# A change to a kernel

A Trainium2 kernel in raw Bass. Each change is traced through the code before it is run; then its result is given, and at the end why.

## The inputs

From the reference program:

~~~python
kernel_name = 'mk_recurrent_d2_jaxref_r8_5f2796'
~~~

The reference program's inputs, by name, type and shape:

~~~text
L0_attn_x: float32 [8, 512, 128]
L0_attn_down_w: float32 [128, 64]
L0_attn_down_b: float32 [64]
L0_attn_up_w: float32 [64, 128]
L0_attn_up_b: float32 [128]
L0_attn_norm1_w: float32 [64]
L0_attn_norm2_w: float32 [128]
L0_attn_qkv1_w: float32 [32, 96]
L0_attn_qkv1_b: float32 [96]
L0_attn_proj1_w: float32 [32, 32]
L0_attn_proj1_b: float32 [32]
L0_attn_rpb1: float32 [19, 8]
L0_attn_qkv2_w: float32 [32, 96]
L0_attn_qkv2_b: float32 [96]
L0_attn_proj2_w: float32 [32, 32]
L0_attn_proj2_b: float32 [32]
L0_attn_rpb2: float32 [39, 8]
L0_attn_ffn_w1: float32 [128, 256]
L0_attn_ffn_b1: float32 [256]
L0_attn_ffn_w2: float32 [256, 128]
L0_attn_ffn_b2: float32 [128]
L0_ffn_gate_w: float32 [8, 128]
L0_ffn_gate_b: float32 [8]
L0_ffn_w1: float32 [8, 256, 128]
L0_ffn_b1: float32 [8, 256]
L0_ffn_w3: float32 [8, 256, 128]
L0_ffn_b3: float32 [8, 256]
L0_ffn_w2: float32 [8, 128, 128]
L0_ffn_b2: float32 [8, 128]
L0_ffn_sw1: float32 [256, 128]
L0_ffn_sb1: float32 [256]
L0_ffn_sw3: float32 [256, 128]
L0_ffn_sb3: float32 [256]
L0_ffn_sw2: float32 [128, 128]
L0_ffn_sb2: float32 [128]
L1_attn_wq: float32 [128, 128]
L1_attn_wk: float32 [128, 128]
L1_attn_wv: float32 [128, 128]
L1_attn_wo: float32 [128, 128]
L1_attn_pope_bias: float32 [16, 8]
L1_ffn_ln_weight: float32 [128]
L1_ffn_router_w: float32 [128, 8]
L1_ffn_w1: float32 [8, 128, 352]
L1_ffn_w3: float32 [8, 128, 352]
L1_ffn_w2: float32 [8, 352, 128]
~~~

## The kernel

This version passes the check below. Parts that the changes do not touch are left out, as marked.

~~~python
from contextlib import ExitStack
import numpy as np
import concourse.bass as bass
from concourse import mybir
F32 = mybir.dt.float32
F32R = mybir.dt.float32r
I32 = mybir.dt.int32
ALU = mybir.AluOpType
ACT = mybir.ActivationFunctionType
AX = mybir.AxisListType
B, T, D = 8, 512, 128
NT = T // 128
TILES = B * NT
E = 8
WIN = (10, 20)
# ... lines 16 to 33 left out
BLK = 512
# ... lines 35 to 46 left out
MROW = 62
# ... lines 48 to 57 left out
def plan0(engine):
    out = []
    for s in range(B + 4):
        for what, b in (("stats", s), ("norm", s - 1), ("down", s - 2), ("raw", s - 3), ("squares", s - 3), ("xi", s - 4)):
            if 0 <= b < B:
                out.append((what, b))
    out.append(("ready",))
    period, step, start = (MOVED["plan"][w] for w in ("period", "step", "start"))
    moved, timed = MOVED.get(engine, {}), []
    def put(at, *items):
        for item in items:
            kind = item[0::2] if item[0] in ("window", "qk", "tail", "pair", "gate", "less", "even") else item[0]
            timed.append((at + moved.get(kind, 0), item))
# ... lines 71 to 81 left out
        for what, at in PIECE_AT.items():
# ... lines 83 to 90 left out
        at = start + step * k
# ... lines 92 to 100 left out
def plan1(engine):
# ... lines 102 to 105 left out
    def embed(at, b):
        for n, par in enumerate((2, 3, 0, 1)):
            put(at + n, ("qk", b, par), ("qkev", b, par))
        for n, which in enumerate((1, 0)):
            put(at + 4 + n, ("exp", b, which))
            put(at + 6 + n, ("ln", b, which))
        put(at + 8, ("mag", b))
        put(at + 10, ("hilo", b))
    for b in range(1, B):
        at = 1 if b == 1 else STEP1 * b - 1
# ... lines 116 to 120 left out
        put(at + 4, ("logits", b), ("logitsev", b), ("hout", b))
    for n in range(ROUTE_PARTS):
        put(ROUTE_AT + n, ("route", n))
    for n in range(2 * TILES):
        put(SEND_AT + n, ("send", n))
    embed(6, 1)
    put(5, ("v", 1), ("vev", 1))
    put(16, ("stack", 2))
    for b in range(2, B):
        embed(32 * b - 20, b)
        put(32 * b - 9, ("v", b), ("vev", b))
    for u in range(3, UNITS):
        put(16 * u - 9, ("stack", u))
    for u in range(UNITS):
        put(16 * u + 16, ("turn", u), ("minus", u))
        for g in range(2):
            at = LEAD + 16 * u + 9 + 8 * g
            put(at, ("oe", 2 * u + g))
            put(at + 1, ("oq", 2 * u + g), ("ot", 2 * u + g))
            if u % 2 and g:
                put(at + 3, ("out", u // 2), ("outev", u // 2))
                put(at + 5, ("wo", u // 2), ("woev", u // 2))
    for j in range(2):
        put(BLOCKS_AT - 9, ("up", j), ("w2", j))
    for j in range(2):
        put(BLOCKS_AT - 1, ("rows", j))
    for b in range(B - 1):
        at = max(BLOCKS_AT + 1 + 8 * b, LEAD + 32 * b + 41)
        put(at, ("get1", b))
        put(at + 5, ("sum1", b))
        put(at + 6, ("mix1", b))
# ... lines 152 to 158 stand in the diff
        n, items = f - LEAD, []
        if 2 * f < STEPS * UNITS:
            items += [("max", s // STEPS, s % STEPS) for s in (2 * f, 2 * f + 1)]
        if 0 <= n < 16 * UNITS:
            items.append(("scores", n // 16, n % 16))
        if n % 2 and 1 <= n // 2 <= 8 * UNITS:
            items.append(("pv", n // 2 - 1))
        for i, item in enumerate(items + slots[f]):
            kind = item[0] + "_first" if item[0] != "max" and f < BLOCKS_AT else item[0]
            timed.append((f + i / 64 + moved.get(kind, 0), item))
    timed += [(BLOCKS_AT - 0.005, item) for item in blocks_plan()]
    return out + [item for _, item in sorted(timed, key=lambda t: t[0])] + [("get1", B - 1), ("sum1", B - 1), ("mix1", B - 1)]
def blocks_plan():
    out = [("xs", 0), ("xrl", 0), ("rows", 2), ("xs", 1), ("xrl", 1), ("rows", 3)]
    for q in range(PARTS + 2):
        j, c = divmod(q, NCH)
        if q < PARTS:
            out += [("h1", q), ("h3", q), ("prod", q)]
            if c == NCH - 1 and j + 2 < NBLK:
                out.append(("up", j + 2))
        if q >= 2:
            out.append(("down", q - 2))
            if (q - 2) % NCH == NCH - 1:
                k = (q - 2) // NCH
                if k + 2 < NBLK:
                    out.append(("w2", k + 2))
                out.append(("yev", k))
                if k + 2 < NBLK:
                    out += [("xs", k + 2), ("xrl", k + 2)]
                if k + 4 < NBLK:
                    out.append(("rows", k + 4))
    return out
def turns0(plan):
    uses = []
    for what, *a in plan:
        if what == "norm":
            uses.append(("xnt", a[0]))
        elif (what, *a) == ("route", 4):
            uses.append(("prefix",))
        elif what == "sorted":
            uses.append(("xs", a[0]))
        elif what == "tail" and a[1] not in (2, 3):
            uses.append((("proj", "up", None, None, "h", "ffn1a", "ffn1b", "ffn2")[a[1]], a[0]))
    return {use: n for n, use in enumerate(uses)}
def turns1(plan):
    uses = []
    for what, *a in plan:
        if what == "norm":
            uses.append(("xnt", a[0]))
        elif (what, *a) == ("route", 4):
            uses.append(("prefix",))
        elif what == "out":
            uses.append(("ott", a[0]))
        elif what in ("logits", "qk", "v", "turn", "oq", "wo", "xs") and (what, a[0]) != ("qk", 0):
            uses.append((what, *a))
    return {use: n for n, use in enumerate(uses)}
SIGNALS = {
    "TensorE":
        "down gpair lpair y qkv S aux_full xit_tp "
        "qk_first one_full ms st pv hid1 hid3 y1",
    "ScalarE":
        "xi_sq qk_free init_a lexp qkv_sb wexp h3g h3l th sqs0 xit split_hi gth "
        "lexp1 xrh sexp soft ex oe th1 y1ev gth1 h hi_k0 hi mhi",
    "GpSimd":
        "prod rstd xi rstd0 x1_b split_lo pstep wsub weven wpv0 wpv1 rstd1 rat emb_k emb_q lo init_p",
# ... lines 224 to 236 stand in the diff
    with ctx:
        sem = {n: ctx.enter_context(nc.semaphore(n)) for n in " ".join(SIGNALS.values()).split()}
        def sb(name, shape, dt=F32, where=ctx):
            return where.enter_context(nc.sbuf_tensor(name, shape, dt))
        XS0D = nc.dram_tensor("XS0D", (SLOTS, D), F32, kind="Internal").ap()
        XS1D = nc.dram_tensor("XS1D", (SLOTS, D), F32, kind="Internal").ap()
        Y0D = nc.dram_tensor("Y0D", (SLOTS, D), F32, kind="Internal").ap()
        Y1D = nc.dram_tensor("Y1D", (SLOTS, D), F32, kind="Internal").ap()
        W1SD = nc.dram_tensor("W1SD", (E, 128, 4 * FF), F32, kind="Internal").ap()
        blocks = lambda d: d.rearrange("(j p t) d -> j p t d", p=128, t=NT)
        X = sb("X", [128, TILES, 128])
        XN = sb("XN", [128, TILES, 128])
        XNT = sb("XNT", [128, B, T])
        IDENT = sb("IDENT", [128, 128])
        ONES = sb("ONES", [128, 128])
        BELOW = sb("BELOW", [128, 128])
        COUNT = sb("COUNT", [128, E + NBLK])
        REV = sb("REV", [128, E])
        NHALF = sb("NHALF", [128, TILES])
        LNW = sb("LNW", [128, 1])
        ROUTW = sb("ROUTW", [128, E])
        WATT = sb("WATT", [128, 6, 128])
        TRIG = sb("TRIG", [128, 4, T])
        POPEB = sb("POPEB", [128, 2])
        PB = sb("PB", [128, 5, 2])
        STAT = sb("STAT", [128, 2, NT, 6])
        MV = sb("MV", [128, TILES, 2])
        VAR = sb("VAR", [128, TILES])
        SCALES = sb("SCALES", [128, 2, TILES])
# ... lines 266 to 329 left out
        QS = sb1("QS", [128, 3, 4, T], F32R)
        KS = sb1("KS", [128, 3, 4, T], F32R)
        V = sb1("V", [128, 2, NT, V_W])
        MAG = sb1("MAG", [128, 4, T])
        EH = sb1("EH", [128, 4, T])
# ... lines 335 to 338 left out
        OT = sb1("OT", [128, NT, 128])
# ... lines 340 to 342 left out
        YE1 = sb1("YE1", [128, 2, NT, 128])
        XS1 = sb1("XS1", [128, 2, NT, 128])
        W2 = sb1("W2", [128, 2, NCH, 128])
        with ExitStack() as early:
            YG = sb1("YG", [128, 2, 2, NT, 128], F32, early)
            X1N = sb1("X1N", [128, 2, NT, 128], F32, early)
            RT1 = sb1("RT1", [128, 10, TILES, E], F32, early)
            GS = sb1("GS", [128, T], F32, early)
        XRH = sb1("XRH", [128, 2, T], F32R)
        XRL = sb1("XRL", [128, 2, T], F32R)
        WH = sb1("WH", [128, 2, 4, FF], F32R)
        TH1 = sb1("TH1", [128, 2, T])
        SL = sb1("SL", [128, 2, T])
        YGF = A4[:, 0:2, :].rearrange("p k (t d) -> p k t d", t=NT)
        PS = ctx.enter_context(nc.psum_tensor("PS", [128, 8, 512], F32))
        first, second = plan0("PE"), plan1("PE")
        AUX, SHARED = turns0(first), turns1(second)
        begin = second.index(("h1", 0))
        end = second.index(("down", PARTS - 1))
        BEFORE = {w: sum(item[0] == w for item in second[:begin]) for w in ("max", "scores")}
        AFTER = {w: next(item for item in second[end:] if item[0] == w)[1:] for w in ("max", "scores")}
        ntok = lambda ap: ap.rearrange("p (t f) -> p t f", t=NT)
        tiles = lambda ap, b: ap[:, NT * b:NT * b + NT]
        shared = lambda b: XNT[:, b].rearrange("p (t d) -> p t d", t=NT)
        def bc(ap, shape, axis):
            return ap.unsqueeze(axis).to_broadcast(shape)
        def aux_filled(eng, *use):
            eng.wait_ge(sem["aux_full"], AUX[use] + 1)
            return PS[:, 7, :]
# ... lines 372 to 377 stand in the diff
            if b:
                eng.wait_ge(sem["hi"], 2 * b)
            else:
                eng.wait_ge(sem["hi_q0"], 1)
                eng.wait_ge(sem["hi_k0"], 1)
        def made(eng, what, b, each, done=None):
            n = (b if b < EARLY else b - EARLY) * each + (each if done is None else done)
            eng.wait_ge(sem[what + ("_v" if b < EARLY else "")], n)
        def window_rows(r, b):
            return (WD[:, b % 2, 0:2] if r else WD[:, b % 2, 2:3]).rearrange("p c (n k) -> p (c n) k", k=WIN[r])
        def products(eng, go, b, c):
            base = GROUPS * b
            if c == 0:
                eng.wait_ge(sem["qkv_sb"], 2 * b + 2)
            if base + c:
                eng.wait_ge(sem["S"], base + c)
            r = int(c < 2)
            q, kk = (QKV[r][:, b % 3, j, :].rearrange("p (w q) -> p w q", q=WIN[r]) for j in range(2))
            flat = G[:].rearrange("p s a -> p (s a)")
            for lo, hi in [(0, 7), (7, 13)] if c == 2 else [(w, w + 1) for w in range(4 * c, 4 + 3 * c)]:
                full = [128, hi - lo, WIN[r], WIN[r]]
                at = WIN[r] ** 2 * (lo - 4 * (c == 1))
                dst = flat[:, at:at + (hi - lo) * WIN[r] ** 2].rearrange("p (w q k) -> p w q k", q=WIN[r], k=WIN[r])
                ins = eng.tensor_tensor(dst, bc(q[:, lo:hi], full, 3), bc(kk[:, lo:hi], full, 2), ALU.mult)
            go("prod" + ("_v" if b < EARLY else ""), ins)
        def less_max(eng, go, r, b):
            eng.wait_ge(sem[f"wmax{r}"], b + 1)
            t = window_rows(r, b)
            go("wsub" + ("_v" if b < EARLY else ""),
# ... lines 407 to 428 left out
        def _(sp):
            x_t = A["x"].rearrange("(g p) d -> p g d", p=128)
            y_t = A["y"].rearrange("(b t p) d -> b p t d", b=B, t=NT)
            def load(dst, src, name):
                sp.dma_start(dst, src).then_inc(sem[name], 16)
# ... lines 434 to 459 left out
            for n, d in enumerate((XS0D, XS1D)):
# ... lines 461 to 470 left out
                for j, m in ((0, 8), (8, 8), (16, NBLK - 16)):
                    dst = d[BLK * j:BLK * (j + m)].rearrange("(p r c) d -> p r (c d)", p=128, c=4)
                    load(dst, bc(ZERO[:, 0:512], [128, m, 512], 1), f"zero{n}")
# ... lines 474 to 495 left out
            def spread(b):
                made(sp, "weven", b, 2)
                for r in (1, 0):
# ... lines 499 to 501 left out
                    for s in range(4):
# ... lines 503 to 506 left out
                        else:
                            n = TURN0 + (s == 3)
                            src = WD[rows, b % 2, 2, 0:n * WIN[0] ** 2]
                            dst = wide[:, TURN0 * s:TURN0 * s + n].rearrange("p w a -> p (w a)")
                            load(dst, bc(src, [32, 4, n * WIN[0] ** 2], 1), "wide0")
            for what, *a in plan0("SP"):
                if (what, *a[1:]) == ("pair", 0):
                    passing(a[0])
                elif (what, *a[1:]) == ("window", SPREAD_AT):
                    spread(a[0])
                elif what == "yev" and a[0] >= B:
                    j = a[0] - B
                    sp.wait_ge(sem["yev"], B + j + 1)
                    load(blocks(Y0D)[j], YE[:, j % 2], f"sto{j % 2}")
                elif what == "split":
                    split(*a)
            layer0_over(sp)
            def stack(u):
                b, half = divmod(u, 2)
                if u == 0:
                    sp.wait_ge(sem["rows01"], 2)
                if u >= 3:
                    sp.wait_ge(sem["pv"], 8 * (u - 2))
                for part, src in (("hi", EH), ("lo", MAG)):
                    lo_done(sp, b) if part == "lo" else hi_done(sp, b)
                    for dst, at, low in ((QS, 0, (0, 0, 1)), (KS, 2, (0, 1, 0))):
                        if u == 0 and dst is KS:
                            continue
                        for r in range(3):
# ... lines 536 to 543 stand in the diff
                    for par in range(2):
                        row = 64 * par + MROW + part
                        at = 32 * (u % 2) + 4 * par
                        load(QS[row:row + 1, u % 3].bitcast(F32), M2[at:at + 4, part, :], f"mst{u % 3}")
            def up_weights(j):
                if j == 0:
                    sp.wait_ge(sem["gw1"], 2)
                e = sp.value_load(EB[1][0:1, j:j + 1], min_val=0, max_val=E - 1)
                if j >= 2:
                    sp.wait_ge(sem["hid3"], NCH * (j - 1))
                load(WH[:, j % 2].rearrange("p s f -> p (s f)").bitcast(F32),
                     W1SD[bass.ds(e, 1)].rearrange("o p f -> p (o f)"), f"wh{j % 2}")
            def down_weights(j):
                e = sp.value_load(EB[1][0:1, j:j + 1], min_val=0, max_val=E - 1)
                if j >= 2:
                    sp.wait_ge(sem["y1"], NCH * (j - 1))
                load(W2[:, j % 2].rearrange("p c d -> p (c d)"),
                     A["w2"][bass.ds(e, 1)].rearrange("o p f -> p (o f)"), f"wd{j % 2}")
            def block_rows(j):
                if j == 0:
                    sp.wait_ge(sem["sent1"], 16 * 2 * TILES)
                if j >= 2:
                    sp.wait_ge(sem["one_full"], SHARED["xs", j - 2] + 1)
                load(XS1[:, j % 2], blocks(XS1D)[j], f"xs1_{j % 2}")
            for what, *a in plan1("SP"):
                if what == "stack":
                    stack(*a)
                elif what == "minus":
                    turn(*a)
# ... lines 573 to 582 left out
                elif what == "mix1":
                    sp.wait_ge(sem["out"], a[0] + 1)
                    load(y_t[a[0]], tiles(X, a[0]), "stored")
            sp.wait_ge(sem["stored"], 16 * B)
        @block.tensor
        def _(pe):
            def signal(ins, name):
                ins.then_inc(sem[name], 1)
            def aux(*use):
                if AUX[use]:
                    pe.wait_ge(sem["aux_free"], AUX[use])
                return PS[:, 7, :]
# ... lines 595 to 610 left out
            def down(b):
# ... lines 612 to 614 left out
                signal(tok_matmul(ntok(PS[:, 4 + b % 2, 0:NT * GD]), XNT[:, b], DOWN[:]), "down")
            def window(b, n):
                if n == 3:
# ... lines 618 to 620 left out
                    signal(turned(PS[0:64, 4, :], tiles(XIR, b)[:, :, 0:64]), "xit_tp")
                if n == 4:
                    pe.wait_ge(sem["xit"], b + 1)
                    for r in range(2):
                        for c in range(3):
                            for g in range(4):
                                a = SHIFT[r] + g * GRP[r]
                                ins = pe.matmul(PS[32 * g:32 * g + 32, 5 - r, c * GRP[r]:(c + 1) * GRP[r]],
# ... lines 629 to 631 left out
                if n - 1 in QK_AT:
# ... lines 633 to 639 left out
                    for s in range(4 - (c == 1)):
                        at = TURN0 * WIN[0] ** 2 * s if c == 2 else CELL * s
                        ins = pe.matmul(PS[32 * s:32 * s + 32, 4 + c % 2, 0:CELL], HEADSUM[:], flat[:, at:at + CELL],
# ... lines 643 to 678 left out
            def pair_up(k, pair):
# ... lines 680 to 686 left out
                for m in range(2):
                    at = 128 * (2 * pair + m)
                    ins = pe.matmul(PS[:, 2 * pair + m, :], w[:, at:at + 128], x, start=True, stop=True)
# ... lines 690 to 695 left out
            def expert_down(p):
# ... lines 697 to 702 left out
                for t in range(NT):
                    out = PS[:, 6, 128 * t:128 * t + 128]
# ... lines 705 to 723 left out
                elif what == "tail":
                    tail(*a)
                elif what == "sorted":
                    sorted_rows(*a)
                elif what == "pair":
                    pair_up(*a)
                elif what == "down_e":
                    expert_down(*a)
            layer0_over(pe)
            def bank(*use):
                n = SHARED[use]
                if n:
                    pe.wait_ge(sem["one_free"], n)
                return PS[:, 7, :], "one_full"
            def norm1(b):
                out, full = bank("xnt", b)
                pe.wait_ge(sem["xn1"], b + 1)
                signal(turned(out, X1N[:, b % 2]), full)
            def logits1(b):
                out, full = bank("logits", b)
                signal(tok_matmul(out[:, 0:NT * E].rearrange("p (t e) -> p t e", e=E), XNT[:, b], ROUTW[:]), full)
            def qk(b, n):
                out, full = bank("qk", b, n) if b else (PS[:, n, :], "qk_first")
                if b == 0:
                    pe.wait_ge(sem["one_free"], SHARED["xnt", 0] + 1)
                signal(pe.matmul(out, WATT[:, n, :], XNT[:, b], start=True, stop=True), full)
            def values(b):
                out, full = bank("v", b)
                signal(tok_matmul(ntok(out), XNT[:, b], WATT[:, 4, :]), full)
# ... lines 753 to 760 stand in the diff
                signal(pe.matmul(PS[:, s % 4, :], QS[rows, u % 3, hp, 128 * t:128 * t + 128], KS[rows, u % 3, hp, :],
                                 start=True, stop=True), "ms")
            def turn(u):
                out, full = bank("turn", u)
                pe.wait_ge(sem["mx"], STEPS // 2 * (u + 1))
                for t in range(NT):
                    ins = pe.transpose(out[0:8, 128 * t:128 * t + 128], MX[:, u % 2, t, :], IDENT[:])
                signal(ins, full)
            def attend(m):
                u, n = divmod(m, 8)
                g, k = divmod(n, NT)
                pe.wait_ge(sem["ex"], 2 * m + 2)
                if n == 0:
                    pe.wait_ge(sem["one_free"], SHARED["v", u // 2] + 1)
                if k == 0 and m:
                    pe.wait_ge(sem["oe"], 2 * u + g)
                for a in range(4):
                    at = (8 * (u % 2) + 4 * g + a) * (HD1 + 1)
                    ins = pe.matmul(PS[32 * a:32 * a + 32, 6, :], V[:, u // 2 % 2, k, at:at + 32], P[:, m % 2, a, :],
                                    start=k == 0, stop=k == NT - 1)
                signal(ins, "pv")
            def scores(u, i):
                n, half = divmod(i, 2)
                g, k = divmod(n, NT)
                m = 8 * u + n
                if i == 0:
                    pe.wait_ge(sem[f"mst{u % 3}"], 16 * 4 * (u // 3 + 1))
                if (u, i) == tuple(AFTER["scores"]):
                    pe.wait_ge(sem["y1ev"], NBLK)
                for a in range(2 * half, 2 * half + 2):
# ... lines 791 to 795 left out
                    signal(pe.matmul(PS[:, 4 + s % 2, :], KS[rows, u % 3, hp, 128 * k:128 * k + 128], QS[rows, u % 3, hp, :],
# ... lines 797 to 803 left out
            def hidden(which, q):
                j, c = divmod(q, NCH)
                f, m = FCH[c]
                if which == 0:
                    if q < 2:
                        pe.wait_ge(sem["mx"], BEFORE["max"] // 2)
                    else:
                        pe.wait_ge(sem["fused"], q - 1)
# ... lines 812 to 814 left out
                out = PS[0:m, 2 * (q % 2) + which, :]
                for n, (w, x) in enumerate(((which, XRH), (which, XRL), (2 + which, XRH))):
                    ins = pe.matmul(out, WH[:, j % 2, w, f:f + m], x[:, j % 2, :], start=n == 0, stop=n == 2)
                signal(ins, ("hid1", "hid3")[which])
# ... lines 819 to 822 left out
            def down1(q):
                j, c = divmod(q, NCH)
                m = FCH[c][1]
                pe.wait_ge(sem["fused"], q + 1)
# ... lines 827 to 832 left out
                for t in range(NT):
                    ins = pe.matmul(PS[:, 4 + j % 2, 128 * t:128 * t + 128], A4[0:m, q % 3, 128 * t:128 * t + 128],
# ... lines 835 to 837 left out
            for what, *a in plan1("PE"):
# ... lines 839 to 842 left out
                elif (what, *a) == ("route", 4):
                    out, full = bank("prefix")
                    pe.wait_ge(sem["hot1"], 1)
# ... lines 846 to 860 left out
                elif what == "out":
                    out, full = bank("ott", a[0])
                    pe.wait_ge(sem["ot"], 4 * a[0] + 4)
# ... lines 864 to 877 left out
        def _(act):
            def go(name, *a, **k):
                act.activation(*a, **k).then_inc(sem[name], 1)
            def norm(b):
                go("aux_free", XNT[:, b], aux_filled(act, "xnt", b), ACT.Copy)
            def window(b, n):
                if n == 3:
                    act.wait_ge(sem["xit_tp"], b + 1)
                    act.activation(XIT[:, 0:T], PS[0:64, 4, :], ACT.Copy, scale=N1W[:, 0:1])
                    go("xit", XIT[:, PADT:PADT + SHIFT[1]], PS[0:64, 4, 0:SHIFT[1]], ACT.Copy, scale=N1W[:, 0:1])
                if n == 4:
# ... lines 889 to 891 left out
                    for r in range(2):
                        act.wait_ge(sem["qkv"], 2 * b + r + 1)
                        for c in range(3):
                            ins = act.activation(QKV[r][:, b % 3, c, :], PS[:, 5 - r, c * GRP[r]:(c + 1) * GRP[r]],
# ... lines 896 to 914 left out
            def gate(k, s):
# ... lines 916 to 919 left out
                go(("h3g", "h3l")[s], H3[:, s, :], PS[:, 2 * s + 1, :], ACT.Identity, bias=bias[:, 2 * s + 1:2 * s + 2])
# ... lines 921 to 936 left out
                    act.wait_ge(sem["init_v"], 3)
                elif what == "squares":
                    b = a[0]
                    act.wait_ge(sem["xi_raw"], b + 1)
                    if b >= 2:
                        act.wait_ge(sem["xi_sq"], b - 1)
                    for t in range(NT):
                        g = NT * b + t
                        ins = act.activation(GL[:, b % 2, 64 * t:64 * t + 64], XIR[:, g, 0:64], ACT.Square, accum_out=SQX[:, g:g + 1])
                    ins.then_inc(sem["xi_sq"], 1)
                elif what == "trig":
                    act.wait_ge(sem["init_v"], 7)
                    go("init_a", PB[:, 3], PB[:, 1], ACT.Sin)
                    go("init_a", PB[:, 4], PB[:, 2], ACT.Sin)
                elif (what, *a) == ("route", 1):
                    act.wait_ge(sem["lsub"], 1)
                    go("lexp", RT0[:, 1], RT0[:, 0], ACT.Exp)
                elif what == "window":
                    window(*a)
                elif what == "tail":
                    tail(*a)
                elif what == "sorted":
                    go("aux_free", XST[:, a[0] % 2, :], aux_filled(act, "xs", a[0]), ACT.Copy)
                elif what == "gate":
                    gate(*a)
                elif what == "silu":
                    silu(*a)
                elif what == "split":
                    split(*a)
# ... lines 966 to 979 stand in the diff
                if step == "exp":
                    for n in (2 * which, 2 * which + 1):
                        if b:
                            act.wait_ge(sem["one_free"], SHARED["qk", b, n] + 1)
                        else:
# ... lines 985 to 991 stand in the diff
            def values(b):
                src, free = bank_filled(act, "v", b)
                if b == 0:
                    act.wait_ge(sem["init_p"], 6)
                if b >= 2:
                    act.wait_ge(sem["pv"], 16 * (b - 1))
                heads = V[:, b % 2, :, 0:H1 * (HD1 + 1)].rearrange("p t (h d) -> p t h d", h=H1)
                act.activation(heads[:, :, :, 0:HD1], src.rearrange("p (t h d) -> p t h d", t=NT, h=H1),
                               ACT.Copy).then_inc(free, 1)
            def scores(u, i):
                n, half = divmod(i, 2)
                m = 8 * u + n
                act.wait_ge(sem["st"], 4 * m + 2 * half + 2)
                if m >= 2:
                    act.wait_ge(sem["pv"], m - 1)
                go("ex", P[:, m % 2, 2 * half:2 * half + 2, :], PS[:, 4:6, :], ACT.Exp, scale=HD1 ** -0.5)
            def gate(q):
                m = FCH[q % NCH][1]
                act.wait_ge(sem["hid1"], q + 1)
                if q >= 2:
                    act.wait_ge(sem["fused"], q - 1)
                go("th1", TH1[0:m, q % 2, :], PS[0:m, 2 * (q % 2), :], ACT.Tanh, scale=0.5)
            def sorted_rows(j):
                src, _ = bank_filled(act, "xs", j)
                if j >= 2:
                    act.wait_ge(sem["hid3"], NCH * (j - 1))
                go("xrh", XRH[:, j % 2, :], src, ACT.Copy, scale=LNW[:, 0:1])
            def block_out(j):
                act.wait_ge(sem["y1"], NCH * (j + 1))
                if j >= 2:
                    act.wait_ge(sem[f"sto1_{j % 2}"], 16 * (j // 2))
# ... lines 1023 to 1036 stand in the diff
                    go("hi_k0", EH[:, 2:4].bitcast(F32R), MAG[:, 2:4], ACT.Copy)
                elif what == "hilo":
                    b = a[0]
                    for which in (1, 0):
                        act.wait_ge(sem[("emb_q", "emb_k")[which]], b)
                        at = slice(2 * which, 2 * which + 2)
                        go("hi", EH[:, at].bitcast(F32R), MAG[:, at], ACT.Copy)
                elif (what, *a) == ("stack", 0):
                    first_keys()
                elif what == "hout":
                    b = a[0]
                    act.wait_ge(sem["xn1"], b + 1)
                    act.wait_ge(sem["rat"], b + 1)
                    act.wait_ge(sem["x0"], b + 1)
                    for t in range(NT):
                        g = NT * b + t
                        ins = act.activation(XN[:, g, :], X1N[:, b % 2, t, :], ACT.Copy, scale=RAT[:, g:g + 1])
                    ins.then_inc(sem["h"], 1)
                elif what == "sum":
                    b = a[0]
                    act.wait_ge(sem["gsum"], b + 1)
                    if b:
                        act.wait_ge(sem["x0"], b)
                    go("gth", GS[:], XNT[:, b], ACT.Silu)
                    if b == 0:
                        act.preload_act_table_set("natural_log_exp_and_others")
                elif what == "normev":
                    src, free = bank_filled(act, "xnt", a[0])
                    act.activation(XNT[:, a[0]], src, ACT.Copy).then_inc(free, 1)
                elif (what, *a) == ("route", 1):
                    act.wait_ge(sem["lsub1"], 1)
                    go("lexp1", RT1[:, 1], RT1[:, 0], ACT.Exp)
                elif what == "qkev":
# ... lines 1070 to 1078 left out
                elif what in ("exp", "ln"):
# ... lines 1080 to 1082 left out
                elif what == "oe":
# ... lines 1084 to 1087 left out
                    go("oe", OE[:, grp % 2, :], PS[:, 6, :], ACT.Copy)
# ... lines 1089 to 1100 left out
                elif what == "sum1":
                    b = a[0]
                    act.wait_ge(sem["gsum1"], b + 1)
# ... lines 1104 to 1107 left out
        def _(pool):
            done = {}
            def go(name, ins):
                done[name] = done.get(name, 0) + 1
                ins.then_inc(sem[name], 1)
                pool.wait_ge(sem[name], done[name])
            def rsqrt(dst, src, scale, eps, name):
                n = src.shape[1]
                go("pstep", pool.tensor_scalar(VAR[:, 0:n], src, scale, eps, ALU.mult, ALU.add))
                go(name, pool.tensor_tensor(dst, VAR[:, 0:n], NHALF[:, 0:n], ALU.pow))
# ... lines 1118 to 1169 left out
            def scales(b):
                pool.wait_ge(sem["stats1"], b + 1)
# ... lines 1172 to 1180 left out
            def gather(b, src, pos, dst, name):
                for k in range(2):
                    for t in range(NT):
                        g = NT * b + t
                        pool.indirect_dma_start(dst[:, k, t, :], None, src,
                                                bass.IndirectOffsetOnAxis(pos[:, k, g:g + 1], 0)).then_inc(sem[name], 16)
            for what, *a in plan1("POOL"):
# ... lines 1188 to 1196 left out
                elif what == "send":
                    n = a[0]
                    g, k = divmod(n, 2)
                    if n == 0:
                        pool.wait_ge(sem["pos1"], 2)
                    pool.wait_ge(sem["mx"], SEND_AT + n - 2)
                    pool.indirect_dma_start(XS1D, bass.IndirectOffsetOnAxis(POS[1][:, k, g:g + 1], 0), XN[:, g, :],
                                            None).then_inc(sem["sent1"], 16)
                elif what == "mag":
# ... lines 1206 to 1208 left out
                    for which in (1, 0):
                        pool.wait_ge(sem["soft"], 2 * b + 2 - which)
                        mag, rel = MAG[:, 2 * which:2 * which + 2], EH[:, 2 * which:2 * which + 2]
                        trig = TRIG[:, 2:4] if which else bc(TRIG[:, 0], [128, 2, T], 1)
                        go("pstep", pool.tensor_tensor(mag, mag, rel, ALU.add))
                        go(("emb_q", "emb_k")[which], pool.tensor_tensor(mag, mag, trig, ALU.mult))
                elif what == "hilo" and a[0]:
                    b = a[0]
                    pool.wait_ge(sem["hi"], 2 * b)
                    go("lo", pool.tensor_tensor(MAG[:], MAG[:], EH[:], ALU.subtract))
                elif what == "get1":
# ... lines 1220 to 1224 left out
                    if b >= 1:
                        pool.wait_ge(sem["gsum1"], b)
                    gather(b, Y1D, POS[1], YGF, "ygf")
        @block.vector
        def _(dve):
            count = [0]
            def go(name, ins):
                ins.then_inc(sem[name], 1)
            def step(ins):
                count[0] += 1
                ins.then_inc(sem["step"], 1)
                dve.wait_ge(sem["step"], count[0])
# ... lines 1237 to 1249 left out
            def normalise(b, dst, scale, name):
                for t in range(NT):
                    ins = dve.tensor_scalar(dst[:, t, :], X[:, NT * b + t, :], MV[:, NT * b + t, 0:1], scale[:, t:t + 1],
# ... lines 1253 to 1328 left out
            def combine(b, yg, gw, dst, first_adds, name):
                for k in range(2):
                    for t in range(NT):
                        g = NT * b + t
                        w = gw[:, k, g:g + 1]
                        if k == 0 and not first_adds:
                            ins = dve.tensor_scalar(dst[:, t], yg[:, k, t], w, None, ALU.mult)
                        else:
                            ins = dve.scalar_tensor_tensor(dst[:, t], yg[:, k, t], w, dst[:, t], ALU.mult, ALU.add)
# ... lines 1338 to 1358 left out
            def window(b, n):
                if n - 2 in QK_AT:
                    c = QK_AT[n - 2]
                    dve.wait_ge(sem["S"], GROUPS * b + c + 1)
# ... lines 1363 to 1368 left out
                    go("S_sb", dve.tensor_tensor(WD[0:rows, b % 2, c], PS[0:rows, 4 + c % 2, 0:CELL],
# ... lines 1370 to 1398 left out
            def gate(k, s):
# ... lines 1400 to 1404 left out
                go(("gused", "lused")[s], dve.scalar_tensor_tensor(UL[:, k % 2, s, :], PS[:, 2 * s, :],
# ... lines 1406 to 1421 left out
            def expert_out(p):
                dve.wait_ge(sem["y"], p + 1)
                y = ntok(PS[:, 6, :])
# ... lines 1425 to 1433 left out
            def trig():
# ... lines 1435 to 1444 left out
                for par in range(2):
                    init(dve.tensor_scalar(TRIG[:, 2 + par, :], TRIG[:, 0, :], PB[:, 1, par:par + 1], None, ALU.mult))
                    init(dve.scalar_tensor_tensor(TRIG[:, 2 + par, :], TRIG[:, 1, :], PB[:, 2, par:par + 1],
                                                  TRIG[:, 2 + par, :], ALU.mult, ALU.add))
            init(dve.memset(ONES[:], 1.0))
            for what, *a in plan0("DVE"):
# ... lines 1451 to 1457 left out
                elif what == "raw":
# ... lines 1459 to 1462 left out
                    go("xi_raw", dve.tensor_tensor(tiles(XIR, b), ntok(PS[:, 4 + b % 2, 0:NT * GD]),
# ... lines 1464 to 1494 left out
            go("rows01", dve.memset(KS[:].bitcast(F32), 1.0))
            go("rows01", dve.memset(QS[:].bitcast(F32), 0.0))
            def embed():
                dve.wait_ge(sem["soft"], 1)
                step(dve.tensor_tensor(MAG[:, 2:4], MAG[:, 2:4], EH[:, 2:4], ALU.add))
                go("emb_k0", dve.tensor_tensor(MAG[:, 2:4], MAG[:, 2:4], TRIG[:, 2:4], ALU.mult))
                dve.wait_ge(sem["soft"], 2)
                mag, rel = MAG[:, 0:2], EH[:, 0:2]
                step(dve.tensor_tensor(mag, mag, rel, ALU.add))
                go("emb_q0", dve.tensor_tensor(mag, mag, bc(TRIG[:, 0], [128, 2, T], 1), ALU.mult))
            def prod(q):
# ... lines 1506 to 1508 left out
                step(dve.scalar_tensor_tensor(u, TH1[0:m, q % 2, :], 1.0, PS[0:m, 2 * (q % 2), :], ALU.add, ALU.mult))
# ... lines 1510 to 1512 left out
                go("fused", dve.tensor_tensor(A4[0:m, q % 3, :], u, PS[0:m, 2 * (q % 2) + 1, :], ALU.mult))
# ... lines 1514 to 1521 left out
                    step(dve.tensor_tensor(g, ntok(th), s, ALU.mult))
                else:
                    step(dve.scalar_tensor_tensor(g, ntok(th), 1.0, g, ALU.add, ALU.mult))
                    step(dve.scalar_tensor_tensor(g, g, 0.5, s, ALU.mult, ALU.mult))
                go("x0" if done == "gth" else "out", dve.tensor_tensor(tiles(X, b), tiles(X, b), g, ALU.add))
            for what, *a in plan1("DVE"):
                if what == "sum":
                    b = a[0]
                    dve.wait_ge(sem[f"yg{b % 2}"], 16 * 8 * (b // 2 + 1))
                    combine(b, YG[:, b % 2], GW[0], shared(b), True, "gsum")
                elif what == "mix":
                    mix(a[0], shared(a[0]), GS[:], tiles(XN, a[0]), "gth")
                elif what == "stats":
                    dve.wait_ge(sem["x0"], a[0] + 1)
                    statistics(a[0], "stats1")
                elif what == "norm":
                    b = a[0]
                    dve.wait_ge(sem["rstd1"], b + 1)
                    if b >= 2:
                        dve.wait_ge(sem["one_full"], SHARED["xnt", b - 2] + 1)
                        dve.wait_ge(sem["h"], b - 1)
                    normalise(b, X1N[:, b % 2], SCALES[:, 0, NT * b:NT * b + NT], "xn1")
                elif what == "logitsev":
                    src, free = bank_filled(dve, "logits", a[0])
                    n = SHARED["logits", a[0]] + 1
                    dve.tensor_copy(tiles(RT1[:, 9], a[0]), src[:, 0:NT * E].rearrange("p (t e) -> p t e", e=E)).then_inc(free, 1)
                    dve.wait_ge(free, n)
                elif what == "route":
                    if a[0] == 0:
                        dve.wait_ge(sem["h"], B)
# ... lines 1552 to 1557 stand in the diff
                    b = a[0]
                    if b == 0:
                        dve.wait_ge(sem["emb_q0"], 1)
                        go("hi_q0", dve.tensor_copy(EH[:, 0:2].bitcast(F32R), MAG[:, 0:2]))
                        dve.wait_ge(sem["hi_k0"], 1)
                        go("lo0", dve.tensor_tensor(MAG[:, 2:4], MAG[:, 2:4], EH[:, 2:4], ALU.subtract))
                        dve.wait_ge(sem["hi_q0"], 1)
                        go("lo0", dve.tensor_tensor(MAG[:, 0:2], MAG[:, 0:2], EH[:, 0:2], ALU.subtract))
                elif what == "max":
                    u, i = a
                    s = STEPS * u + i
                    hp, t, par = i // 8, i // 2 % 4, i % 2
                    if i == 0 and u >= 2:
                        dve.wait_ge(sem["one_full"], SHARED["turn", u - 2] + 1)
                    if par:
                        dve.wait_ge(sem["ms"], s + 1)
                        go("mx", dve.tensor_reduce(MX[:, u % 2, t].rearrange("p (o h) -> p o h", o=2)[:, :, hp],
                                                   PS[:, s % 4 - 1:s % 4 + 1, :], AX.X, ALU.max))
                elif what == "minus":
                    u = a[0]
                    src, free = bank_filled(dve, "turn", u)
                    dve.wait_ge(sem["mhi"], u + 1)
                    m2 = M2[32 * (u % 2):32 * (u % 2) + 8]
                    dve.scalar_tensor_tensor(m2[:, 1, :].bitcast(F32R), src[0:8], -1.0, m2[:, 0, :],
                                             ALU.mult, ALU.subtract).then_inc(free, 1)
                    dve.wait_ge(free, SHARED["turn", u] + 1)
                    dve.sem_inc(sem["m2"], 1)
                elif what == "ot":
                    grp = a[0]
                    src, free = bank_filled(dve, "oq", grp)
# ... lines 1588 to 1592 left out
                    dst = OT[:].rearrange("p t (h d) -> p t h d", h=H1)[:, :, 4 * (grp % 4):4 * (grp % 4) + 4]
                    dve.tensor_tensor(dst, o[:, :, :, 0:HD1], bc(den, [128, NT, 4, HD1], 3), ALU.mult).then_inc(free, 1)
                    dve.wait_ge(free, SHARED["oq", grp] + 1)
                    dve.sem_inc(sem["ot"], 1)
# ... lines 1597 to 1600 left out
                elif what == "sum1":
# ... lines 1602 to 1606 left out
                    combine(b, YGF, GW[1], ntok(A4[:, 2, :]), False, "gsum1")
                elif what == "mix1":
                    mix(a[0], ntok(A4[:, 2, :]), TH1[:, 0, :], shared(a[0]), "gth1")
def kernel(**inputs):
# ... lines 1611 to 1614 left out
    def expert(w1, w3, b1, b3, w2):
        w = np.stack([w1[::2], w3[::2], w1[1::2], w3[1::2]]).transpose(2, 0, 1).reshape(128, 512)
        b = np.stack([b1[::2], b3[::2], b1[1::2], b3[1::2]], 1)
        return np.concatenate([w, b, w2.T], 1)
    wb = np.stack([expert(*(g[f"L0_ffn_{n}"][e] for n in ("w1", "w3", "b1", "b3", "w2"))) for e in range(E)])
# ... lines 1620 to 1623 left out
    heads = np.array([[(2 * (4 * half + j) + par) * HD1 + d
                       for half in range(2) for c in range(2) for d in range(HD1) for j in range(4)] for par in range(2)])
    watt = np.stack([g[f"L1_attn_{n}"].T[:, heads[par]] for n in ("wq", "wk") for par in range(2)]
# ... lines 1627 to 1631 left out
    trig = np.stack([np.concatenate([cos, sin] * 2), np.concatenate([-sin, cos] * 2)], 1).astype(np.float32)
# ... lines 1633 to 1638 left out
    qkvb = np.tile(np.stack([g[f"L0_attn_qkv{r + 1}_b"].reshape(3, 32).T for r in range(2)], 1), (4, 1, 1))
    mask = [np.zeros((128, n), np.float32) for n in (4 * WIN[0] ** 2, CELL)]
    for r, (row, at) in enumerate(((120, 3 * WIN[0] ** 2), (24, 0))):
# ... lines 1642 to 1644 left out
        mask[r][row:row + 8, at:at + w * w] = last.reshape(-1)
# ... lines 1646 to 1680 left out
~~~

## The check

Each version is built for the chip and then run in the instruction-level simulator with its race detector on. The run must end, and the outputs must be finite and agree with the reference within bounds. A version can fail by a data race, a semaphore race, a deadlock, NaN or inf, wrong values, a read of memory that it has not written, or a refusal by the build. The simulator fills memory that was never written with NaN and refuses most reads of bytes that still belong to an earlier tile.

## Change 1, to the kernel above

~~~diff
--- before.py
+++ after.py
@@ -152,7 +152,7 @@
     out = [("get", 0), ("sum", 0), ("mix", 0), ("stats", 0), ("get", 1), ("norm", 0), ("normev", 0)]
     for n in (2, 3, 0, 1):
         out += [("qk", 0, n), ("qkev", 0, n)]
-    out += [("exp", 0, 1), ("exp", 0, 0), ("ln", 0, 1), ("ln", 0, 0), ("mag", 0), ("hilo", 0), ("stack", 0), ("hout", 0),
+    out += [("exp", 0, 1), ("ln", 0, 1), ("exp", 0, 0), ("ln", 0, 0), ("mag", 0), ("hilo", 0), ("stack", 0), ("hout", 0),
             ("v", 0), ("vev", 0), ("logits", 0), ("logitsev", 0), ("stack", 1)]
     moved, timed = MOVED1.get(engine, {}), []
     for f in range(count):
@@ -224,13 +224,13 @@
     "VectorE":
         "init_v stats xn xi_raw prod_v wsub_v weven_v wpv0_v wpv1_v S_sb wmax0 wmax1 wsum wout0 wout1 "
         "lsub hot eb pos gw gused lused gg lc a yev x1 h0 s_done gsum x0 step "
-        "rows01 stats1 xn1 lsub1 hot1 eb1 pos1 gw1 emb_q0 hi_q0 lo0 mx m2 fused ot gsum1 out emb_k0",
+        "rows01 stats1 xn1 lsub1 hot1 eb1 pos1 gw1 relu0 emb_q0 hi_q0 lo0 mx m2 fused ot gsum1 out emb_k0",
     "the last reader of a shared bank":
         "aux_free one_free",
     "DMA":
         "x_in0 x_in1 x_in2 x_in3 w_a w_b w_c zero0 zero1 sent wb0 wb1 wb2 wb3 xs0 xs1 sto0 sto1 yg0 yg1 "
         "wide0 wide1 staged split_out sent1 wh0 wh1 wd0 wd1 xs1_0 xs1_1 sto1_0 sto1_1 ygf "
-        "stk0 stk1 stk2 mst0 mst1 mst2 stored",
+        "stk_a stk0 stk1 stk2 mst0 mst1 mst2 stored",
 }
 def build(nc, A):
     ctx = ExitStack()
@@ -372,6 +372,8 @@
         def bank_filled(eng, *use):
             eng.wait_ge(sem["one_full"], SHARED[use] + 1)
             return PS[:, 7, :], sem["one_free"]
+        def pair_rows(src, at, j):
+            return src[j:64:4, at, :]
         def lo_done(eng, b):
             eng.wait_ge(*((sem["lo"], b) if b else (sem["lo0"], 2)))
         def hi_done(eng, b):
@@ -536,8 +538,15 @@
                             for par in range(2):
                                 row = 64 * par + 16 * r
                                 if low[r] == (part == "lo"):
-                                    load(dst[row:row + 16, u % 3].bitcast(F32), src[64 * half:64 * half + 64, at + par, :],
-                                         f"stk{u % 3}")
+                                    if u == 0:
+                                        load(dst[row:row + 16, 0, 0].bitcast(F32), pair_rows(src, at + par, 0), "stk_a")
+                                    else:
+                                        load(dst[row:row + 16, u % 3].bitcast(F32), src[64 * half:64 * half + 64, at + par, :],
+                                             f"stk{u % 3}")
+                if u == 0:
+                    for src, row, par in [(EH, 0, 0), (EH, 0, 1), (EH, 16, 0), (EH, 16, 1), (MAG, 32, 0), (MAG, 32, 1)]:
+                        for j in range(1, 4):
+                            load(QS[64 * par + row:64 * par + row + 16, 0, j].bitcast(F32), pair_rows(src, par, j), "stk0")
             def turn(u):
                 for part in range(2):
                     sp.wait_ge(sem[("mhi", "m2")[part]], u + 1)
@@ -753,8 +762,10 @@
             def row_max(u, i):
                 s = STEPS * u + i
                 hp, t, par = i // 8, i // 2 % 4, i % 2
-                if i == 0:
-                    pe.wait_ge(sem[f"stk{u % 3}"], 16 * 12 * (u // 3 + 1))
+                if u == 0 and i == 0:
+                    pe.wait_ge(sem["stk_a"], 16 * 12)
+                if i == (0 if u else 8):
+                    pe.wait_ge(sem[f"stk{u % 3}"], 16 * (12 * (u // 3 + 1) + 24 * (u % 3 == 0)))
                 if s >= 4 and par == 0:
                     pe.wait_ge(sem["mx"], s // 2 - 1)
                 rows = slice(64 * par, 64 * par + MROW)
@@ -966,14 +977,19 @@
             layer0_over(act)
             def relu_abs(b, n):
                 if n == 2 and b:
+                    if b == 1:
+                        act.wait_ge(sem["stk_a"], 16 * 12)
                     for u in (2 * b - 2, 2 * b - 1):
-                        act.wait_ge(sem[f"stk{u % 3}"], 16 * 12 * (u // 3 + 1))
+                        act.wait_ge(sem[f"stk{u % 3}"], 16 * (12 * (u // 3 + 1) + 24 * (u % 3 == 0)))
                 if b:
                     src, free = bank_filled(act, "qk", b, n)
                 else:
                     act.wait_ge(sem["qk_first"], (n + 2) % 4 + 1)
                     src, free = PS[:, n, :], sem["qk_free"]
-                act.activation(EH[:, n, :], src, ACT.Relu)
+                if b:
+                    act.activation(EH[:, n, :], src, ACT.Relu)
+                else:
+                    act.wait_ge(sem["relu0"], (n + 2) % 4 + 1)
                 act.activation(MAG[:, n, :], src, ACT.Abs).then_inc(free, 1)
             def softplus(b, which, step):
                 at = slice(2 * which, 2 * which + 2)
@@ -985,7 +1001,7 @@
                             act.wait_ge(sem["qk_free"], (n + 2) % 4 + 1)
                     go("sexp", MAG[:, at], MAG[:, at], ACT.Exp, scale=-1.0)
                 else:
-                    if which:
+                    if which and b:
                         act.preload_act_table_set("natural_log_exp_and_others")
                     act.wait_ge(sem["sexp"], 2 * b + 2 - which)
                     go("soft", MAG[:, at], MAG[:, at], ACT.Ln, bias=1.0)
@@ -1023,14 +1039,19 @@
                 go("y1ev", YE1[:, j % 2].rearrange("p t d -> p (t d)"), PS[:, 4 + j % 2, :], ACT.Copy, scale=0.5)
             def first_keys():
                 act.wait_ge(sem["rows01"], 2)
+                placed = []
                 for part, src in (("hi", EH), ("lo", MAG)):
                     act.wait_ge(sem["lo0" if part == "lo" else "hi_k0"], 1)
                     for r in range(3):
                         if (r == 1) == (part == "lo"):
                             for par in range(2):
                                 row = 64 * par + 16 * r
-                                act.dma_start(KS[row:row + 16, 0].bitcast(F32),
-                                              src[0:64, 2 + par, :]).then_inc(sem["stk0"], 16)
+                                act.dma_start(KS[row:row + 16, 0, 0].bitcast(F32),
+                                              pair_rows(src, 2 + par, 0)).then_inc(sem["stk_a"], 16)
+                                placed.append((src, row, 2 + par))
+                for src, row, at in placed:
+                    for j in range(1, 4):
+                        act.dma_start(KS[row:row + 16, 0, j].bitcast(F32), pair_rows(src, at, j)).then_inc(sem["stk0"], 16)
             for what, *a in plan1("ACT"):
                 if (what, *a) == ("hilo", 0):
                     act.wait_ge(sem["emb_k0"], 1)
@@ -1552,6 +1573,11 @@
                         dve.wait_ge(sem["one_free"], 1 + max(SHARED["logits", b] for b in range(B)))
                         dve.wait_ge(sem["rat"], B)
                     route(1, RT1, 1.0, *a)
+                elif what == "qkev" and a[0] == 0:
+                    n = a[1]
+                    dve.wait_ge(sem["qk_first"], (n + 2) % 4 + 1)
+                    go("relu0", dve.tensor_scalar(EH[:, n, :], PS[:, n, :], 0.0, None, ALU.max))
+                    dve.wait_ge(sem["relu0"], (n + 2) % 4 + 1)
                 elif what == "mag" and a[0] == 0:
                     embed()
                 elif what == "hilo":
~~~

### Trace

1. The diff, hunk by hunk.
- Hunk 1 (`plan1`): batch 0 order becomes exp(0,1), ln(0,1), exp(0,0), ln(0,0). Touches `MAG`, `sexp`, `soft`.
- Hunk 2 (`SIGNALS`): new semaphores `relu0` and `stk_a`.
- Hunk 3: new `pair_rows(src, at, j)` returning `src[j:64:4, at, :]`, shape [16, 512], partition step 4.
- Hunk 4 (`stack` on SP): for u = 0, slot 0 of `QS` is loaded per j; j = 0 on `stk_a`, j = 1..3 on `stk0`.
- Hunk 5 (`row_max` on PE): new wait on `stk_a`; the `stk{u % 3}` wait gains 24 DMAs for u % 3 == 0 and moves to i == 8 for u = 0.
- Hunk 6 (`relu_abs` on ACT): same new counts; for b = 0 the Relu into `EH` goes and a `relu0` wait comes. PSUM banks 0..3.
- Hunk 7 (`softplus`): table preload skipped for b = 0.
- Hunk 8 (`first_keys` on ACT): `KS` slot 0 loaded per j, on `stk_a` and `stk0`.
- Hunk 9 (DVE): new `qkev` for batch 0, `EH[:, n, :]` = max(`PS[:, n, :]`, 0), signalling `relu0`.

2. Reordered softplus. Do the waits still match the increments? exp(0,1) makes `sexp` 1; ln(0,1) waits `2 * b + 2 - which` = 1 and makes `soft` 1; exp(0,0) makes `sexp` 2; ln(0,0) waits 2 and makes `soft` 2. DVE `embed` waits `soft` 1 for `MAG[:, 2:4]` (which = 1) and 2 for `MAG[:, 0:2]` (which = 0). The exps wait `qk_free` at `(n + 2) % 4 + 1`: 1, 2 for n = 2, 3 and 3, 4 for n = 0, 1, all issued earlier on ACT. Every count names the intended producer.

3. Removed preload. With b = 0, Exp, Ln, Exp, Ln run with no preload in `softplus`. The printed line `if b == 0: act.preload_act_table_set("natural_log_exp_and_others")` in `sum` follows the Silu of ("sum", 0), and the items between it and the exps on ACT are Copy, Abs and Copy-class functions. The Trainium skill, "ScalarE: Activation LUTs", states that this set holds exp and ln and that cheap functions such as copy and abs are in every set. The right table is active.

4. Relu moved to DVE. PE signals `qk_first` in order n = 2, 3, 0, 1, giving 1, 2, 3, 4, equal to `(n + 2) % 4 + 1`. DVE waits that value, reads bank n, and makes `relu0` 1, 2, 3, 4 in the same order. Can ACT and DVE meet in one bank? ACT runs `act.wait_ge(sem["relu0"], (n + 2) % 4 + 1)` before its Abs on bank n, so DVE has finished with bank n; DVE's next read is another bank. The operands are legal: one PSUM input, fp32 SBUF output.

5. Readers and neighbours of the new `EH` writes. `embed` on DVE reads `EH[:, 2:4]` and `EH[:, 0:2]` after `dve.wait_ge(sem["relu0"], ...)` has passed 4. ACT's overwrite `go("hi_k0", EH[:, 2:4]...)` waits `emb_k0`, which follows the `step` that read `EH`. The next PE write to banks 0..3 is `row_max(0, 0)`, behind `stk_a`, whose DMAs follow `hi_k0`, `lo0` and so every read of those banks. Is there a cycle? PE's qk(0, n) waits `one_free` from ACT's `normev`, which precedes `qkev` on ACT; DVE's `qkev` follows ("norm", 0). Nothing waits backwards.

6. Mapping of `pair_rows`. The old DMA moved `src[0:64, at, :]` ([64, 512]) into `dst[row:row + 16, 0]` ([16, 4, 512]); in element order source partition p lands at row p // 4, j = p % 4. The new DMA for j takes partitions j, j+4, ..., j+60 into rows 0..15 at index j. For j = 3: 3, 7, ..., 63, 16 partitions, in bounds. The data placed is the same. SP's list matches `low = (0, 0, 1)`: `EH` for rows 0 and 16, `MAG` for row 32. ACT's `placed` has `EH` at r = 0, 2 and `MAG` at r = 1. Is a partition step of 4 in dim 0 legal? The one-row step rule in the Trainium skill, "SBUF — State Buffer", is stated for compute engines; for DMA the partition comes from dim 0, which is where the step sits here. Whether the builder accepts a step of 4 there, the Trainium skill does not say; this stays an open risk.

7. Semaphore counts. `stk_a`: SP skips `KS` for u = 0, so hi gives r = 0, 1 × 2 par = 4 DMAs and lo gives 2; ACT gives 4 + 2. Total 12 DMAs = 192 = `16 * 12`, the full total. `stk0` for u = 0: SP 6 × 3 = 18, ACT 6 × 3 = 18, total 36 = 576. Formula at u = 0: 16 × (12 + 24) = 576. At u = 3: 36 + 12 = 48 DMAs, formula 16 × (24 + 24) = 768. At u = 6: 60 DMAs, 16 × (36 + 24) = 960. At u = 15: 36 + 5 × 12 = 96, 16 × (72 + 24) = 1536. `stk1` at u = 1: 192, unchanged. Can stack(3) increments meet the wait for 576? `sp.wait_ge(sem["pv"], 8 * (u - 2))` holds stack(3) until PE has finished `attend` of unit 0, after `row_max(0, 8)`. ACT's waits on 576 and on `stk_a` 192 come in relu_abs(1, 2), whose results feed `hi` ≥ 2 long before stack(3).

8. Later wait for u = 0. `hp = i // 8`: i = 0..7 read `QS[rows, 0, 0, ...]` and `KS[rows, 0, 0, :]` only, rows 0..61 or 64..125. Rows 0..47 and 64..111 come from the `stk_a` DMAs; the rest from the memsets, ordered through `rows01` 2, which SP and ACT wait before those DMAs. The j = 1..3 DMAs in flight write other free-dim ranges. At i = 8, hp = 1 and the wait for 576 precedes the matmul. `scores(0, ·)` follows `turn(0)`, which waits `mx` for all of unit 0.

9. Source readiness. SP's j ≥ 1 loads come after `hi_done` and `lo_done` (`lo0` 2) in the same queue. ACT's come after `hi_k0` 1 and `lo0` 1, the first `lo0` being `MAG[:, 2:4]`. DVE's subtracts only read `EH`, so they do not conflict with the DMAs reading it.

10. Overwrite of `EH`/`MAG` by batch 1. The first is relu_abs(1, 2), which waits `stk_a` 192, `stk0` 576 and `stk1` 192; stack(0) and stack(1) are issued in the untimed head of the plan, so those values arrive. n = 3, 0, 1 follow on ACT. All 60 reading DMAs have landed first.

11. Weighing. Counts agree, each wait is a full total, and bank access is serialised by `relu0`. The riskiest new access is `row_max(0, 0..7)` reading slot 0 while 36 DMAs still write it, closed by `hp = i // 8` together with `pe.wait_ge(sem["stk_a"], 16 * 12)` and the wait at i == 8. The remaining doubt is a refusal of the partition-strided DMA source, which no printed line establishes. The forecast is a pass.

Verdict before the run: it passes the check (chance of passing: 77 in 100).

### Result

The version passed the check. It also gave the right result on a Trainium2 chip.

## Why change 1 passed

A near version failed with a data race:

~~~text
PsumBankConflict: PSUM bank conflict (core 0): Activation READ(PS) and the earlier DVE READ(PS) both use PSUM bank 2, partitions 0-31, and nothing orders them: the earlier instruction is DVE instruction #534 and engine Activation is only synchronized with DVE instructions through #533.
Prior Instruction I-12367 : DVE TensorScalarPtr wait:S[qk_first]>=1 out=[dt.float32@EH_set+1024:[[2048, 128], [1, 512]]] in=[dt.float32@PS_set+1024:[[4096, 128], [1, 512]], 0] op0=AluOpType.max reverse0=False op1=AluOpType.bypass reverse1=False apply_transpose=False is_tensor_scalar_addr=False is_scalar_tensor_tensor=False is_tensor_tensor_scan=False negate_second_output=False  update:S[step]++1
[cut]
~~~

From that version to this one:

~~~diff
--- before.py
+++ after.py
@@ -225,5 +225,5 @@
         "init_v stats xn xi_raw prod_v wsub_v weven_v wpv0_v wpv1_v S_sb wmax0 wmax1 wsum wout0 wout1 "
         "lsub hot eb pos gw gused lused gg lc a yev x1 h0 s_done gsum x0 step "
-        "rows01 stats1 xn1 lsub1 hot1 eb1 pos1 gw1 emb_q0 hi_q0 lo0 mx m2 fused ot gsum1 out emb_k0",
+        "rows01 stats1 xn1 lsub1 hot1 eb1 pos1 gw1 relu0 emb_q0 hi_q0 lo0 mx m2 fused ot gsum1 out emb_k0",
     "the last reader of a shared bank":
         "aux_free one_free",
@@ -989,4 +989,6 @@
                 if b:
                     act.activation(EH[:, n, :], src, ACT.Relu)
+                else:
+                    act.wait_ge(sem["relu0"], (n + 2) % 4 + 1)
                 act.activation(MAG[:, n, :], src, ACT.Abs).then_inc(free, 1)
             def softplus(b, which, step):
@@ -1575,5 +1577,6 @@
                     n = a[1]
                     dve.wait_ge(sem["qk_first"], (n + 2) % 4 + 1)
-                    step(dve.tensor_scalar(EH[:, n, :], PS[:, n, :], 0.0, None, ALU.max))
+                    go("relu0", dve.tensor_scalar(EH[:, n, :], PS[:, n, :], 0.0, None, ALU.max))
+                    dve.wait_ge(sem["relu0"], (n + 2) % 4 + 1)
                 elif what == "mag" and a[0] == 0:
                     embed()
~~~

The change puts two readers on PSUM banks 0..3 for batch 0: DVE's new `tensor_scalar(EH[:, n, :], PS[:, n, :], 0.0, None, ALU.max)` and ACT's `act.activation(MAG[:, n, :], src, ACT.Abs)`. In the near version both wait only on `qk_first` at `(n + 2) % 4 + 1`, so that semaphore releases them together. The deciding rule comes from the Trainium skill, "PSUM — Partial Sum Buffer": two engines on one bank and quadrant at once collide, two reads included.

The line that keeps it right is `act.wait_ge(sem["relu0"], (n + 2) % 4 + 1)`, paired with `go("relu0", ...)` on the DVE instruction itself. For n = 2, 3, 0, 1 the values are 1, 2, 3, 4.

The near version signalled that instruction with `step(...)`, which only DVE waits on, and ACT had no wait. The message shows this: I-12367 waits `qk_first>=1`, does `max` on bank 2 (n = 2, the first trip) and updates `step`; ACT is synchronized only through DVE #533, one short of #534. The ACT read is likely the Abs, which the cut message does not name. In the starting kernel both reads were on ACT, so no second engine read the bank at that point. Message and skill agree.

The trace in hindsight. Step 4 decided it: it asked whether ACT and DVE meet in one bank and closed on the `relu0` wait. Steps 7 and 8 recount correctly (192; 576, 768, 960, 1536).

The figure in step 10, "All 60 reading DMAs", stands: `stk_a` 12, `stk0` 36 and `stk1` 12 sum to 60. 

The doubt of step 6 is settled: the partition-step-4 DMA source built, and the chip result was right. Step 3 rested partly on left-out ACT lines, and step 8 on the left-out value of `STEPS`. Step 11 ranked the slot 0 reads riskiest; the near version failed at the bank of step 4.

To carry over. When one of two PSUM reads in one bank and quadrant moves to another engine, check that the second read is ordered after the first, as here by a semaphore incremented by the first reader's instruction and waited on by the second engine with the matching count; a shared wait on the matmul does not keep two readers out of one bank.
